# A change to a kernel

A Trainium2 kernel in raw Bass. Each change is traced through the code before it is run; then its result is given, and at the end why.

## The inputs

From the reference program:

~~~python
kernel_name = 'mk_gnn_resnorm_d2_gnn_r8_c708e9'
~~~

The reference program's inputs, by name, type and shape:

~~~text
x: float32 [12500, 128]
src: int32 [200000]
dst: int32 [200000]
edge_attr3_1x32: float32 [200000, 1, 32]
edge_type_5: int32 [200000]
edge_weight1: float32 [200000, 1]
L0_gnn_w1: float32 [640, 128]
L0_gnn_b1: float32 [640]
L0_gnn_g1: float32 [128]
L0_gnn_be1: float32 [128]
L0_gnn_w2: float32 [640, 128]
L0_gnn_b2: float32 [640]
L0_gnn_g2: float32 [128]
L0_gnn_be2: float32 [128]
L1_gnn_W_in: float32 [128, 128]
L1_gnn_Wf1: float32 [32, 128]
L1_gnn_bf1: float32 [128]
L1_gnn_Wf2: float32 [128, 128]
L1_gnn_bf2: float32 [128]
L1_gnn_Wo1: float32 [128, 128]
L1_gnn_bo1: float32 [128]
L1_gnn_Wo2: float32 [128, 128]
L1_gnn_bo2: float32 [128]
~~~

## The kernel

This version passes the check below. Parts that the changes do not touch are left out, as marked.

~~~python
import numpy as np
import concourse.bass as bass
from concourse import mybir
from contextlib import ExitStack
N, E, D, T, RBF = 12500, 200000, 128, 5, 32
EPS = 1e-5
P = 128
TD = T * D
WINDOW = 128
GROUP_TILES = 4
GROUP_EDGES = GROUP_TILES * P
HALF_TILES = 2 * GROUP_TILES
ITER_TILES = 2 * HALF_TILES
COLS_HALF = HALF_TILES * P
ITERS = -(-E // (ITER_TILES * P))
HALVES = 2 * ITERS + 2
TILES = ITERS * ITER_TILES
GATHER_SLOTS = 4
PAIRS = ITERS // 2
MSG_SLOTS = 4
MSG_COLS = 16 * 512
COLS = TILES + GATHER_SLOTS * HALF_TILES
GROUPS = TILES // GROUP_TILES
RANGE_PARTS = GROUPS // GROUP_TILES
BLOCKS = -(-N // P)
NPAD = BLOCKS * P
WIDE = 512
WIDE_STEPS = -(-N // WIDE)
CHUNKS = -(-NPAD // WIDE)
NBUF = CHUNKS * WIDE
X_PARTS = 5
X_COLS = N // X_PARTS
BN_CHUNK = 500
SLOTS = 6
OUT_SLOTS = 8
TRANS_ITERS = BLOCKS // SLOTS
LOOP4Y = (CHUNKS - 1) // 4
LOOP8Y = (CHUNKS - 1) // OUT_SLOTS
STORE_LAG = 5
POOL_CHUNKS = CHUNKS - 3
HIGH = BLOCKS
HOT = GROUP_TILES * HIGH
ROW = D + 16
STEP_SLOTS = 8
HOT_SLOTS = 4
FIRST_ITERS = 56
GROUPS_IN = [FIRST_ITERS * GROUP_TILES, GROUPS - FIRST_ITERS * GROUP_TILES]
STEPS_IN = [g + BLOCKS - 1 for g in GROUPS_IN]
BESIDE = ITERS - FIRST_ITERS - 1
CHUNKS_IN = CHUNKS - 1
CHUNK_ITERS = ITERS - CHUNKS_IN
FIRST_STEPS = BESIDE * STEP_SLOTS
STEPS = FIRST_STEPS + STEPS_IN[1]
STEP_LOOPS = (STEPS_IN[1] - 2) // STEP_SLOTS
STEP_COLS = STEPS + 7
FAR = 1.0e6
EXP_LN_SET = 6
assert ITERS % 2 == 0 and FIRST_ITERS % 2 == 0 and CHUNK_ITERS % 2 == 0
assert X_COLS * X_PARTS == N and X_COLS % BN_CHUNK == 0 and GROUPS % 4 == 0
assert FIRST_STEPS >= STEPS_IN[0] and FIRST_STEPS <= WIDE and HOT <= WIDE and 4 * LOOP4Y == OUT_SLOTS * LOOP8Y == CHUNKS - 1
def gnn_program(nc, dram, out):
    f32, bf16, i32, i16 = mybir.dt.float32, mybir.dt.bfloat16, mybir.dt.int32, mybir.dt.int16
    ALU, ACT, AX = mybir.AluOpType, mybir.ActivationFunctionType, mybir.AxisListType
    ds = bass.ds
    ctx = ExitStack()
    with ctx:
        def sb(name, shape, dt=f32):
            return ctx.enter_context(nc.sbuf_tensor(name, shape, dt))
        def pb(name, shape):
            return ctx.enter_context(nc.psum_tensor(name, shape, f32))
        def sem(name):
            return ctx.enter_context(nc.semaphore(name))
        table = [nc.dram_tensor(f"messages_{i}", (NPAD, TD), f32).ap() for i in range(2)]
        htable = nc.dram_tensor("h_in", (NBUF, D), f32).ap()
        x1_rows = nc.dram_tensor("x1_rows", (CHUNKS * P, WIDE), f32).ap()
        sorted_rows = nc.dram_tensor("sorted_rows", (TILES * P, ROW), f32).ap()
        dst_rows = nc.dram_tensor("dst_rows", (RANGE_PARTS + 1, 4 * GROUP_EDGES), i16).ap()
        base_dram = nc.dram_tensor("group_base", (RANGE_PARTS, 4), i32).ap()
        span_dram = nc.dram_tensor("group_span", (RANGE_PARTS, 4), i32).ap()
        buf_x = sb("buf_x", [P, NBUF])
        buf_a = sb("buf_a", [P, NBUF])
        src_idx = sb("src_idx", [P, COLS], i32)
        msg_idx = sb("msg_idx", [P, COLS], i32)
        dst_local = sb("dst_local", [P, COLS])
        cutoff = sb("cutoff", [P, COLS])
        base_row = sb("base_row", [1, GROUPS + 4], i32)
        base_bc = sb("base_bc", [P, GROUPS], i32)
        span_bc = sb("span_bc", [P, GROUPS], i32)
        flag_f = sb("flag_f", [P, 1])
        flag_i = sb("flag_i", [P, 1], i32)
        idx_stage = sb("idx_stage", [P, GATHER_SLOTS, HALF_TILES], i32)
        edge_rows = sb("edge_rows", [P, 2 * HALF_TILES * ROW])
        onehot = sb("onehot", [P, 2, HALF_TILES, WINDOW])
        work = sb("work", [P, 10 * WIDE])
        x_onehot = sb("x_onehot", [P, GROUP_TILES, WIDE])
        x_rem = sb("x_rem", [P, GROUP_TILES])
        h_stage = sb("h_stage", [P, 2, P])
        ones_d = sb("ones_d", [P, P])
        iota_f = sb("iota_f", [P, WIDE])
        part_i = sb("part_i", [P, 1], i32)
        part_f = sb("part_f", [P, 1])
        w_types = [sb(f"w_types_{i}", [P, TD]) for i in range(2)]
        b_types = [sb(f"b_types_{i}", [P, TD]) for i in range(2)]
        gamma = [sb(f"gamma_{i}", [P, 1]) for i in range(2)]
        beta = [sb(f"beta_{i}", [P, 1]) for i in range(2)]
        w_in = sb("w_in", [P, D])
        ident = sb("ident", [P, P])
        wf1 = sb("wf1", [RBF + 1, D])
        wf2 = sb("wf2", [P, D])
        biases = sb("biases", [1, 2, D])
        bias_rest = sb("bias_rest", [1, 2, 2, D])
        bias_parts = sb("bias_parts", [1, 3, 2, D], bf16)
        bias_rows = sb("bias_rows", [3, 2, D], bf16)
        ones_rows = sb("ones_rows", [3, P], bf16)
        filter_bias = sb("filter_bias", [P, D])
        biased = sb("biased", [P, WIDE])
        cut_stage = sb("cut_stage", [P, 2, HALF_TILES])
        wo1 = sb("wo1", [P, D])
        bo1 = sb("bo1", [P, 1])
        wo2 = sb("wo2", [P, D])
        src_high = sb("src_high", [P, COLS], bf16)
        earlier = sb("earlier", [P, P], bf16)
        ones_b = sb("ones_b", [P, P], bf16)
        first_place = sb("first_place", [P, 2, HOT])
        block_end = sb("block_end", [P, 2])
        block_end_i = sb("block_end_i", [P, 1], i32)
        beyond_blocks = sb("beyond_blocks", [P, 1])
        bn_mv = sb("bn_mv", [P, 2])
        bn_scale = sb("bn_scale", [P, 1])
        bn_shift = sb("bn_shift", [P, 1])
        bn_tmp = sb("bn_tmp", [P, 2])
        eps_col = sb("eps_col", [P, 1])
        zero_col = sb("zero_col", [P, 1])
        half_col = sb("half_col", [P, 1])
        bn_cols = [first_place[:, 0, 0:N // BN_CHUNK * 6], work[:, 0:N // BN_CHUNK * 6]]
        bn_raw = [c.rearrange("p (c s) -> p c s", s=6) for c in bn_cols]
        ln_cols = msg_idx[:, 0:OUT_SLOTS * 40].bitcast(f32)
        ln_raw = ln_cols[:, 0:OUT_SLOTS * 24].rearrange("p (c s) -> p c s", s=6)
        ln_mv = ln_cols[:, OUT_SLOTS * 24:OUT_SLOTS * 32].rearrange("p (c s) -> p c s", s=2)
        ln_log, ln_rstd = (ln_cols[:, OUT_SLOTS * (32 + 4 * i):OUT_SLOTS * (36 + 4 * i)] for i in range(2))
        half_cols = HALF_TILES * D
        gathered = [[c.rearrange("p (t n) -> p t n", t=HALF_TILES) for c in (
            edge_rows[:, 0:half_cols], edge_rows[:, half_cols:2 * half_cols],
            spare[:, at:at + half_cols], spare[:, at + half_cols:at + 2 * half_cols])]
            for spare, at in ((buf_x, 0), (buf_a, 3 * WIDE))]
        msg_halves = [c[:, h * HALF_TILES * ROW:(h + 1) * HALF_TILES * ROW].rearrange("p (t n) -> p t n", t=HALF_TILES)
                      for c in (edge_rows, buf_a[:, MSG_COLS:MSG_COLS + 2 * HALF_TILES * ROW]) for h in range(2)]
        out_rows = work[:, 0:SLOTS * TD].rearrange("p (q n) -> p q n", q=SLOTS)
        stage5 = work[:, :].rearrange("p (a j n) -> p a j n", a=5, j=2)
        abs_z, relu_z, log_z, soft = (stage5[:, a] for a in range(4))
        soft_halves = [stage5[:, 3], stage5[:, 2]]
        high_hot = work[:, SLOTS * TD:SLOTS * TD + 2 * HOT].bitcast(bf16).rearrange("p (h j n) -> p h j n", h=2, j=2)
        picked = work[:, 3 * WIDE:3 * WIDE + 2 * HOT].rearrange("p (j n) -> p j n", j=2)
        lanes = work[:, 3 * WIDE + 2 * HOT:3 * WIDE + 4 * HOT].rearrange("p (j n) -> p j n", j=2)
        lane_counts = first_place[:, 1, :].bitcast(bf16).rearrange("p (i n) -> p i n", i=2)
        place_stage = work[:, SLOTS * TD + 3 * HOT:SLOTS * TD + 3 * HOT + 2 * HALF_TILES].rearrange("p (h t) -> p h t", h=2)
        x1_stage = buf_a[:, 2 * WIDE:3 * WIDE]
        rows_in = buf_a[:, 2 * WIDE:2 * WIDE + STEP_SLOTS * GROUP_TILES * ROW].rearrange("p (q t n) -> p q t n", q=STEP_SLOTS, t=GROUP_TILES)
        x_in, squares, centred = (work[:, i * WIDE:(i + 1) * WIDE] for i in range(3))
        square_sum, sd, rstd = (buf_a[:, 10432 + 8 * i:10436 + 8 * i] for i in range(3))
        h_rows = buf_a[:, 8 * WIDE:9 * WIDE]
        y_rows = [c[:, i * WIDE:(i + 1) * WIDE] for c in (edge_rows, onehot[:, :, :, :].rearrange("p h t n -> p (h t n)"))
                  for i in range(4)]
        dst_bc = buf_a[:, 0:COLS_HALF].bitcast(i16).rearrange("p (h n) -> p h n", h=2)
        h_edge = buf_a[:, 6144:7168].rearrange("p (j n) -> p j n", j=2)
        h_win = buf_a[:, 7168:7680].rearrange("p (h j n) -> p h j n", h=2, j=2)
        x_dst = buf_a[:, 7680:8192]
        x_h = buf_a[:, 5632:5632 + P]
        places = msg_idx
        f_sb = buf_a[0:RBF + 1, 10496:10496 + 4 * GROUP_EDGES].rearrange("p (h j n) -> p h j n", h=2, j=2)
        spread = onehot[:, :, :, :].rearrange("p h t n -> p h (t n)")
        step_hot = [work[:, i * WIDE:(i + 1) * WIDE].rearrange("p (t n) -> p t n", t=GROUP_TILES) for i in (2, 3, 8, 9)]
        window_at = dst_local[:, 0:STEP_COLS]
        step_group = dst_local[0:1, STEP_COLS:2 * STEP_COLS].bitcast(i32)
        step_column = src_high[0:1, 0:2 * STEP_COLS].bitcast(i32)
        x1_in = buf_a[:, 12 * WIDE:16 * WIDE].rearrange("p (q n) -> p q n", q=4)
        spare_hots = [x_onehot[:, 2 * i:2 * i + 2, :].rearrange("p a (t n) -> p (a t) n", n=WINDOW) for i in range(2)]
        hots = [onehot[:, 0], onehot[:, 1]] + spare_hots
        dst_groups = buf_a[0:RANGE_PARTS, 0:4 * GROUP_EDGES].bitcast(i32).rearrange("p (g n) -> p g n", g=4)
        dst_short = buf_a[0:RANGE_PARTS, 4 * GROUP_EDGES:6 * GROUP_EDGES].bitcast(i16)
        dst_tiles = onehot[:, :, :, :].rearrange("p h t n -> p (h t n)")[:, 0:COLS].bitcast(i32)
        src_split = onehot[:, :, :, :].rearrange("p h t n -> p (h t n)")[:, 0:COLS].bitcast(i32)
        type_tiles = edge_rows[:, 0:COLS].bitcast(i32)
        block_counts = [x_onehot[:, i, 0:HOT] for i in range(2)]
        block_ends, end_column = x_onehot[:, 2, 0:HOT], x_onehot[:, 3, 0:HIGH]
        step_reached = x_onehot[:, 3, HIGH:HIGH + (STEPS + 2) // 2].bitcast(bf16)
        iota_i = x_onehot[:, 0, :].bitcast(i32)
        range_f = x_onehot[0:RANGE_PARTS, 1, 0:8].rearrange("p (a g) -> p a g", a=2)
        range_i = x_onehot[0:RANGE_PARTS, 1, 8:16].bitcast(i32).rearrange("p (a g) -> p a g", a=2)
        off_f = x_onehot[0:RANGE_PARTS, 1, 16:24].rearrange("p (a g) -> p a g", a=2)
        limits = x_onehot[0:RANGE_PARTS, 1, 24:27]
        banks = pb("banks", [P, 8 * WIDE])
        ps_a = [banks[:, 2 * i * WIDE:2 * (i + 1) * WIDE] for i in range(3)]
        ps_b = [banks[:, (4 + i) * WIDE:(5 + i) * WIDE] for i in range(4)]
        ps_z = [ps_a[0][:, j * WIDE:(j + 1) * WIDE] for j in range(2)]
        ps_w = [ps_a[1][:, j * WIDE:(j + 1) * WIDE] for j in range(2)]
        ps_sums = [[bank[:, j * WINDOW:(j + 1) * WINDOW] for j in range(2)]
                   for bank in (ps_b[0], ps_b[1], ps_b[3], ps_a[0][:, WIDE:2 * WIDE])]
        ps_extra = ps_b[2]
        ps_counts = [ps_b[3][:, 0:HOT], ps_a[1][:, 0:HOT]]
        ps_before = [ps_a[0][:, WIDE:WIDE + HOT], ps_a[1][:, WIDE:WIDE + HOT]]
        ps_steps = [ps_b[2][:, 0:FIRST_STEPS], ps_b[3][:, 0:STEPS_IN[1]]]
        ps_seg = [ps_b[2][:, 0:P], ps_b[0][:, 0:P], ps_b[1][:, 0:P]]
        ps_h, ps_c = ps_b[0:2], ps_b[2:4]
        ps_mean, ps_hrows, ps_xrows = ps_w[0], ps_w[1], ps_b[2]
        ps_iota = ps_a[0][:, 0:WINDOW]
        ps_step_iota = ps_b[3][:, WIDE - P:WIDE]
        s_range_in, s_edges_in, s_const_in = sem("range_in"), sem("edges_in"), sem("const_in")
        s_x_in = [sem(f"x_in_{i}") for i in range(X_PARTS)]
        s_iota, s_setup = sem("iota_made"), sem("setup_step")
        s_short, s_short_out = sem("rows_shortened"), sem("short_rows_out")
        s_range_out, s_range_back = sem("range_stored"), sem("range_back")
        s_parts_in, s_bias_split = sem("bias_rows_in"), sem("bias_split")
        s_bn, s_bn_sd = [sem(f"bn_step_{i}") for i in range(2)], [sem(f"bn_sd_{i}") for i in range(2)]
        s_h_ready = [sem(f"h_ready_{i}") for i in range(2)]
        s_mm_done = [sem(f"transform_done_{i}") for i in range(2)]
        s_row_ready = [sem(f"rows_ready_{i}") for i in range(2)]
        s_row_out = [[sem(f"rows_out_{i}_{q}") for q in range(SLOTS)] for i in range(2)]
        s_clear = [sem(f"acc_cleared_{i}") for i in range(2)]
        s_idx = [sem(f"idx_ready_{i}") for i in range(3)]
        s_gather = [[sem(f"gathered_{h}_{j}") for j in range(2)] for h in range(GATHER_SLOTS)]
        s_onehot = [sem(f"onehot_ready_{i}") for i in range(2)]
        s_agg = [sem(f"agg_ready_{i}") for i in range(2)]
        s_acc = [sem(f"acc_done_{i}") for i in range(2)]
        s_xoh = [sem(f"extra_onehot_{i}") for i in range(3)]
        s_xagg = [sem(f"extra_agg_{i}") for i in range(3)]
        s_xt_in = sem("x_chunk_in")
        s_y, s_mean, s_yc, s_sq, s_sd, s_rsd = (sem(n) for n in (
            "y_done", "mean_ready", "centred", "squares_summed", "sd_done", "sd_inverted"))
        s_rows, s_x1, s_hrow = sem("rows_turned"), sem("x1_done"), sem("h_rows_ready")
# ... lines 231 to 258 left out
        SUMS = 8
        AHEAD = 3
        def scattered(uses):
            return uses * (16 * HALF_TILES)
        RANGE_LINKS = 11
        def turns(engine, first, end, rolled=False):
            if rolled:
                with engine.Fori(first, end) as r:
                    yield r
            else:
                yield from range(first, end)
# ... lines 270 to 288 left out
                def store_messages(n, q):
                    sp.wait_ge(s_row_ready[rnd], n + (1 + SLOT3))
                    sp.dma_start(table[rnd][ds(n * P, P), :], out_rows[:, q, :]).then_inc(s_row_out[rnd][q], 16)
# ... lines 292 to 300 left out
            def load_attributes(h, half):
                sp.dma_start(f_sb[0:RBF, h, :, :], dram["attr"][ds(half * (2 * RBF), 2 * RBF), :]
                             .rearrange("(j r) n -> r j n", j=2)).then_inc(s_f_in[h], 16)
            def load_ends(h, half):
                sp.dma_start(dst_bc[:, h, :], dst_flat[0:1, ds(half * COLS_HALF, COLS_HALF)].broadcast_to([P, COLS_HALF])
                             ).then_inc(s_edge_in[h], 16)
# ... lines 307 to 309 left out
            def load_x(m):
                sp.dma_start(x_in, dram["xT"][:, ds(m * WIDE, WIDE)]).then_inc(s_xt_in, 16)
            def store_chunk(m):
                sp.wait_ge(s_hrow, m + (1 + SLOT2))
                sp.dma_start(htable[ds(m * WIDE, WIDE), :].rearrange("(b p) n -> p b n", p=P),
                             h_rows.rearrange("p (b n) -> p b n", b=4)).then_inc(s_hout, 16)
                sp.wait_ge(s_x1, m + (1 + SLOT2))
                sp.dma_start(x1_rows[ds(m * P, P), :], x1_stage).then_inc(s_x1out, 16)
# ... lines 318 to 325 left out
            def load_windows(h, bases):
                for j in range(2):
                    sp.dma_start(h_win[:, h, j, :], htable[ds(bases[j], WINDOW), :]).then_inc(s_win_in[h], 16)
            def load_bases(r):
                return nc.values_load_multi_w_load_instructions(
                    base_row[0:1, ds(r * 4, 4)], engines=[mybir.EngineType.SP], min_val=0, max_val=N - WINDOW,
                    skip_runtime_bounds_check_because="computed as a minimum with N - WINDOW")[1]
            bases = load_bases(0)
            flag = nc.sync.value_load(flag_i[0:1, 0:1], min_val=0, max_val=1)
            def first_windows():
                for h in range(2):
                    load_windows(h, bases[2 * h:2 * h + 2])
            def last_chunk():
                store_chunk(CHUNKS_IN)
                sp.wait_ge(s_hout, 16 * CHUNKS + 16)
                sp.wait_ge(s_x1out, 16 * CHUNKS + 16)
            def load_steps(k, j, n, used):
                groups = nc.values_load_multi_w_load_instructions(
                    step_group[0:1, ds(k, 4)], engines=[mybir.EngineType.SP], min_val=0,
                    max_val=(GROUPS - 1) * GROUP_EDGES, skip_runtime_bounds_check_because="computed from the sorted places")[1]
                for i in range(n):
                    q = j + i
                    sp.wait_ge(s_seg, used + q)
                    sp.dma_start(rows_in[:, q, :, :].rearrange("p t n -> p (t n)"),
                                 sorted_rows[ds(groups[i], GROUP_EDGES), :].rearrange("(p t) n -> p (t n)", p=P)
                                 ).then_inc(s_step_in[q], 16)
# ... lines 352 to 396 left out
            def load_x1(m):
                sp.dma_start(x1_in[:, m % 4, :], x1_rows[m * P:(m + 1) * P, :]).then_inc(s_x1_in[m % 4], 16)
            def store_rows(m):
                sp.wait_ge(s_fin[m >= POOL_CHUNKS], m + 1 - POOL_CHUNKS * (m >= POOL_CHUNKS))
                sp.dma_start(out[m * WIDE:(m + 1) * WIDE, :].rearrange("(b p) n -> p b n", p=P),
                             y_rows[m % OUT_SLOTS].rearrange("p (b n) -> p b n", b=4)).then_inc(s_fin_out[m % OUT_SLOTS], 16)
# ... lines 403 to 472 left out
            def normalise(q):
                for b in range(4):
                    row, cols = q * 4 + b, y_rows[q][:, b * P:(b + 1) * P]
                    last = nc.gpsimd.tensor_scalar(cols, cols, ln_mv[:, row, 0:1], ln_rstd[:, row:row + 1],
                                                   ALU.subtract, ALU.mult)
                last.then_inc(s_fin[0], 1)
# ... lines 479 to 488 left out
        def _(act):
# ... lines 490 to 494 left out
                def normalised(n, j):
                    act.wait_ge(s_mm_done[rnd], n + 1)
                    nc.scalar.activation(h_stage[:, j % 2, :], feat[:, ds(n * P, P)], ACT.Relu,
                                         bias=bn_shift[:, 0:1], scale=bn_scale[:, 0:1]).then_inc(s_h_ready[rnd], 1)
# ... lines 499 to 556 left out
            def inverse_deviation(steps, q, chunks):
                act.wait_ge(s_ln_mv, steps * 4 + 4 * chunks)
                act.sem_inc(s_ln_turn, 1)
                rows = slice(q * 4, (q + chunks) * 4)
                nc.scalar.activation(ln_log[:, rows], ln_mv[:, rows, 1], ACT.Ln, bias=eps_col[:, 0:1]).then_inc(s_ln, 1)
                act.wait_ge(s_ln, steps + 1)
                act.sem_inc(s_ln_turn, 1)
                nc.scalar.activation(ln_rstd[:, rows], ln_log[:, rows], ACT.Exp, scale=-0.5).then_inc(s_ln, 1)
            def softplus_chunks(r, first):
                for j in range(OUT_SLOTS):
                    m = r * OUT_SLOTS + j
                    out_softplus(m, j % 2)
                    if j % 2 and not (first and j == 1):
                        inverse_deviation(m - 3, (j - 3) % OUT_SLOTS, 2)
            softplus_chunks(0, True)
# ... lines 572 to 577 left out
        def _(dve):
            chain_sem, chain_at = None, 0
            def begin_chain(s, at=0):
                nonlocal chain_sem, chain_at
                chain_sem, chain_at = s, at
            def link(ins):
                nonlocal chain_at
                chain_at += 1
                ins.then_inc(chain_sem, 1)
                dve.wait_ge(chain_sem, chain_at)
# ... lines 588 to 604 left out
            def set_up():
# ... lines 606 to 616 left out
                link(nc.vector.tensor_scalar(src_split, src_idx[:, :], 7, None, ALU.arith_shift_right))
                link(nc.vector.tensor_copy(src_high[:, :], src_split))
                full, rest = divmod(E, P)
                if rest:
# ... lines 621 to 630 left out
                link(nc.vector.memset(ones_rows[:, :], 1.0))
                link(nc.vector.memset(ones_b[:, :], 1.0))
                link(nc.vector.tensor_scalar(earlier[:, :], iota_f[:, 0:P], part_f[:, 0:1], None, ALU.is_gt))
                link(nc.vector.tensor_scalar(beyond_blocks[:, :], part_f[:, :], float(BLOCKS), float(2 * STEPS),
# ... lines 635 to 645 left out
            def node_stats(rnd, feat, c):
                nc.vector.bn_stats(bn_raw[rnd][:, ds(c, 1), :].rearrange("p o s -> p (o s)"),
                                   feat[:, ds(c * BN_CHUNK, BN_CHUNK)]).then_inc(s_bn[rnd], 1)
# ... lines 649 to 662 left out
                def add_bias(n, q, stored):
                    dve.wait_ge(s_mm_done[rnd], n + (1 + SLOT2))
                    dve.wait_ge(s_row_out[rnd][q], stored)
                    nc.vector.tensor_tensor(out_rows[:, q, :], ps_a[q % 3][:, 0:TD], b_types[rnd][:, :],
                                            ALU.add).then_inc(s_row_ready[rnd], 1)
# ... lines 668 to 672 left out
            def stage_indices(p, half, slot):
                rows = msg_idx if p < 2 else places
                nc.vector.tensor_copy(idx_stage[:, slot, :], rows[:, ds(half * HALF_TILES, HALF_TILES)]).then_inc(s_idx[p], 1)
            def build_onehot(p, half, slot):
                shape = [P, HALF_TILES, WINDOW]
                nc.vector.tensor_tensor(
                    hots[slot], ps_iota.unsqueeze(1).broadcast_to(shape),
                    dst_local[:, ds(half * HALF_TILES, HALF_TILES)].unsqueeze(2).broadcast_to(shape),
                    ALU.is_equal).then_inc(s_onehot[p], 1)
            def build_high(p, it, h):
                shape = [P, HALF_TILES, HIGH]
                nc.vector.tensor_tensor(
                    high_hot[:, h, :, :].rearrange("p j (t n) -> p (j t) n", t=GROUP_TILES),
                    ps_iota[:, 0:HIGH].unsqueeze(1).broadcast_to(shape),
                    src_high[:, ds(it * ITER_TILES + h * HALF_TILES, HALF_TILES)].unsqueeze(2).broadcast_to(shape),
                    ALU.is_equal).then_inc(s_hot[p], 1)
            def count_lanes(k, h, j, i):
                dve.wait_ge(s_hot[0], k + 1)
                dve.wait_ge(s_count, k * 2 + (j + 1))
                nc.vector.tensor_tensor(lane_counts[:, i, :], lane_counts[:, i, :], high_hot[:, h, j, :], ALU.add
                                        ).then_inc(s_count, 1)
            def load_lanes(i):
                if i:
                    dve.wait_ge(s_picked, 2 * FIRST_ITERS)
                nc.vector.tensor_copy(lanes[:, 0, :], first_place[:, i, :]).then_inc(s_passed, 1)
            def pair_lanes(k, h, i):
                dve.wait_ge(s_hot[1], k + 1)
                dve.wait_ge(s_passed, k + (i + 1))
                nc.vector.tensor_tensor(lanes[:, 1, :], lanes[:, 0, :], high_hot[:, h, 0, :], ALU.add).then_inc(s_paired, 1)
            def pick_places(k, h):
                dve.wait_ge(s_paired, k + 1)
                dve.wait_ge(s_placed, k + SLOT2)
                nc.vector.tensor_tensor(picked, lanes, high_hot[:, h, :, :], ALU.mult).then_inc(s_picked, 1)
            def pass_lanes(k, h):
                dve.wait_ge(s_picked, k + 1)
                nc.vector.tensor_tensor(lanes[:, 0, :], lanes[:, 1, :], high_hot[:, h, 1, :], ALU.add).then_inc(s_passed, 1)
            def add_places(k, h):
                dve.wait_ge(s_picked, k + 1)
                dve.wait_ge(s_placed_out, k + 1)
                nc.vector.tensor_reduce(place_stage[:, h, :].rearrange("p (j t) -> p j t", j=2),
                                        picked.rearrange("p j (t n) -> p j t n", t=GROUP_TILES), AX.X,
                                        ALU.add).then_inc(s_placed, 1)
            def keep_places(it, h, k):
                dve.wait_ge(s_placed, k + (1 + SLOT2))
                nc.vector.tensor_copy(places[:, ds(it * ITER_TILES + h * HALF_TILES, HALF_TILES)], place_stage[:, h, :]
                                      ).then_inc(s_placed_out, 1)
            def keep_counts():
                begin_chain(s_first)
                dve.wait_ge(s_closed, 2)
                for i in range(2):
                    link(nc.vector.tensor_copy(block_counts[i].rearrange("p (n t) -> p n t", t=GROUP_TILES),
                                               ps_counts[i].rearrange("p (t n) -> p n t", t=GROUP_TILES)))
                    link(nc.vector.tensor_copy(first_place[:, i, :], ps_before[i]))
# ... lines 726 to 747 left out
            def steps_reached():
                begin_chain(s_reached)
                for i in range(2):
                    n = (FIRST_STEPS, STEPS_IN[1])[i]
                    link(nc.vector.tensor_scalar(step_reached[:, i * FIRST_STEPS:i * FIRST_STEPS + n], iota_f[:, 0:n],
                                                 block_end[:, i:i + 1], None, ALU.is_ge))
# ... lines 754 to 768 left out
            def accumulate(p, acc, r, h, j, bases, slot):
                g = r * 4 + (2 * h + j)
                dve.wait_ge(s_agg[p], r * 2 + (h + 1))
                dve.wait_ge(s_acc[p], g + SUMS)
                at = acc[:, ds(bases[2 * h + j], WINDOW)]
                nc.vector.tensor_tensor(at, at, ps_sums[slot][j], ALU.add).then_inc(s_acc[p], 1)
            def beyond_window(p, acc, r, h):
                for j in range(2):
# ... lines 777 to 788 left out
                    with dve.Fori(0, WIDE_STEPS) as b:
# ... lines 790 to 798 left out
                        at = acc[:, ds(b * WIDE, WIDE)]
                        nc.vector.tensor_tensor(at, at, ps_extra[:, :], ALU.add)
                    nc.vector.drain()
            def load_bases(r):
                return nc.values_load_multi_w_load_instructions(
                    base_row[0:1, ds(r * 4, 4)], engines=[mybir.EngineType.DVE], min_val=0, max_val=N - WINDOW,
                    skip_runtime_bounds_check_because="computed as a minimum with N - WINDOW")[1]
            def y_chunk(m):
                dve.wait_ge(s_xt_in, m * 16 + 16)
                chunk = buf_x[:, ds(m * WIDE, WIDE)]
                nc.vector.scalar_tensor_tensor(out=chunk, in0=x_in, scalar=2.0, in1=chunk, op0=ALU.mult,
                                               op1=ALU.add).then_inc(s_y, 1)
            def centre(m):
                dve.wait_ge(s_mean, m + 1)
                dve.wait_ge(s_rows, m + SLOT2)
                nc.vector.tensor_tensor(centred, buf_x[:, ds(m * WIDE, WIDE)], ps_mean, ALU.subtract).then_inc(s_yc, 1)
# ... lines 815 to 852 left out
            def round_loop(p, acc, first, end, i, beyond):
                for r2 in turns(dve, first // 2, end // 2, beyond):
                    for u in range(2):
                        r = r2 * 2 + u
                        bases = load_bases(r)
                        for h in range(2):
                            round_half(p, acc, r, u, h, i, bases, beyond)
            def hots_ahead(p):
                for half in range(1, AHEAD):
                    build_onehot(p, half, half)
            def count_beyond():
                round_loop(0, buf_a, 0, FIRST_ITERS, 0, True)
                round_loop(0, buf_a, FIRST_ITERS, ITERS, 1, True)
                dve.wait_ge(s_acc[0], GROUPS + SUMS)
                with dve.Fori(0, CHUNKS_IN) as c:
                    node_stats(1, buf_a, c)
# ... lines 869 to 891 left out
            def chunk_step(r, u, first):
                m = r - CHUNK_ITERS
                bases = load_bases(r)
                if not first:
                    scale_rows(m - 1)
                dve.wait_ge(s_acc[1], r * 4 + SUMS)
# ... lines 898 to 946 left out
            def soft_half(k, h):
                for j in range(2):
                    dve.wait_ge(s_act, k * 6 + (6 + j))
                    nc.vector.scalar_tensor_tensor(out=soft_halves[h][:, j, :], in0=ps_z[j], scalar=0.0,
                                                   in1=abs_z[:, j, :], op0=ALU.max, op1=ALU.add).then_inc(s_soft, 1)
            def spread_half(it, h):
                dve.wait_ge(s_edge_in[h], it * 16 + 16)
                for j in range(2):
                    nc.vector.tensor_scalar(spread[:, h, j * WIDE:(j + 1) * WIDE], dst_bc[:, h, j * WIDE:(j + 1) * WIDE],
                                            part_f[:, 0:1], None, ALU.is_equal).then_inc(s_spread, 1)
            def stage_cutoff(it, h):
                nc.vector.tensor_copy(cut_stage[:, h, :],
                                      cutoff[:, ds(it * ITER_TILES + h * HALF_TILES, HALF_TILES)]).then_inc(s_cut, 1)
# ... lines 960 to 981 left out
                            tile = slice(t * D, (t + 1) * D)
                            at = h_edge[:, ds(j, 1), tile].rearrange("p o n -> p (o n)")
                            cut = cut_stage[:, h, ds(j * GROUP_TILES + t, 1)]
                            last = nc.vector.scalar_tensor_tensor(out=at, in0=ps_w[0][:, tile], scalar=cut, in1=at,
                                                                  op0=ALU.mult, op1=ALU.add)
                        last.then_inc(s_xadd, 1)
                    nc.vector.drain()
            def step_onehot(k, q, loaded):
                shape = [P, GROUP_TILES, P]
                dve.wait_ge(s_step_in[q], loaded)
                dve.wait_ge(s_seg, k + 1 + (STEP_SLOTS - HOT_SLOTS))
                nc.vector.scalar_tensor_tensor(
                    out=step_hot[q % HOT_SLOTS], in0=rows_in[:, q, :, D:D + 1].broadcast_to(shape),
                    scalar=window_at[:, ds(k, 1)], in1=ps_step_iota.unsqueeze(1).broadcast_to(shape),
                    op0=ALU.subtract, op1=ALU.is_equal).then_inc(s_step_hot, 1)
            def load_columns(k):
                return nc.values_load_multi_w_load_instructions(
                    step_column[0:1, ds(k, 4)], engines=[mybir.EngineType.DVE], min_val=0, max_val=NPAD - P,
                    skip_runtime_bounds_check_because="computed from the sorted places")[1]
            def add_segment(k, q, column, bank):
                dve.wait_ge(s_seg, k + (1 + STEP_SLOTS))
                dve.wait_ge(s_added, k + SLOT2)
                at = buf_x[:, ds(column, P)]
                nc.vector.tensor_tensor(at, at, ps_seg[bank], ALU.add).then_inc(s_added, 1)
            def convolution_step(r, u, uses, beyond, adding=False, last_turn=False):
                for h in range(2):
                    k = r * 2 + h
                    if adding:
                        turn = r - (FIRST_ITERS + 1)
                        columns = load_columns(turn * STEP_SLOTS + 4 * h)
                    def add_step(i):
                        q = 4 * h + i
                        n = turn * STEP_SLOTS + q
                        if not last_turn or q + 2 < STEP_SLOTS:
                            step_onehot(n + 2, (q + 2) % STEP_SLOTS, turn * 16 + 16 * ((q + 2) // STEP_SLOTS + 1))
                        add_segment(n, q, columns[i], 0)
                    spread_half(r + h, 1 - h)
                    if adding:
                        add_step(0)
                    dve.wait_ge(s_hcopy, k * 2 + ((2 + SLOT2) if beyond else SLOT2))
                    stage_cutoff(r + h, 1 - h)
                    if adding:
                        add_step(1)
                    if beyond:
                        spread_beyond(r, h)
                    dve.wait_ge(s_cut, k + 4)
                    messages = msg_halves[2 * u + h]
                    if uses is not None:
                        dve.wait_ge(s_scat[2 * u + h], scattered(uses))
                    stage_indices(2, k, 2 * u + h)
                    nc.vector.tensor_copy(messages[:, :, D],
                                          src_idx[:, ds(r * ITER_TILES + h * HALF_TILES, HALF_TILES)]).then_inc(s_tagged, 1)
                    soft_half(k + 1, 1 - h)
                    dve.wait_ge(s_w, k + 1)
                    for j in range(2):
                        dve.wait_ge(s_msg, k * 2 + (j + SLOT2))
                        tiles = "p (t n) -> p t n"
                        in_tiles = biased.rearrange(tiles, t=GROUP_TILES)
                        nc.vector.tensor_tensor(in_tiles, ps_w[j].rearrange(tiles, t=GROUP_TILES),
                                                filter_bias[:, :].unsqueeze(1).broadcast_to([P, GROUP_TILES, D]),
                                                ALU.add).then_inc(s_biased, 1)
                        dve.wait_ge(s_biased, k * 2 + (j + 1))
                        dve.wait_ge(s_hcopy, k * 2 + (j + 1 + SLOT2))
                        nc.vector.tensor_tensor(messages[:, j * GROUP_TILES:(j + 1) * GROUP_TILES, 0:D], in_tiles,
                                                h_edge[:, j, :].rearrange(tiles, t=GROUP_TILES), ALU.mult
                                                ).then_inc(s_msg, 1)
                        if adding:
                            add_step(2 + j)
            scale_rows(CHUNKS_IN - 1)
            dve.wait_ge(s_acc[1], GROUPS + SUMS)
            y_chunk(CHUNKS_IN)
            stage_cutoff(0, 0)
            dve.wait_ge(s_cut, 2)
            spread_half(0, 0)
            centre(CHUNKS_IN)
            for c in (edge_rows, buf_a[:, MSG_COLS:MSG_COLS + 2 * HALF_TILES * ROW]):
                nc.vector.memset(c.rearrange("p (t n) -> p t n", n=ROW)[:, :, D:ROW], 0.0).then_inc(s_cut, 1)
            scale_rows(CHUNKS_IN)
            soft_half(0, 0)
            dve.wait_ge(s_cut, 4)
            dve.wait_ge(s_placed_out, 2 * ITERS + SLOT2)
            dve.wait_ge(s_zeroed, CHUNKS)
            def convolution(beyond):
                convolution_step(0, 0, None, beyond)
                nc.vector.tensor_copy(ps_step_iota, iota_f[:, 0:P]).then_inc(s_cleared, 1)
                steps_reached()
                step_table()
                dve.wait_ge(s_cleared, 1)
                convolution_step(1, 1, None, beyond)
                for r2 in turns(dve, 1, FIRST_ITERS // 2, beyond):
                    for u in range(2):
                        convolution_step(r2 * 2 + u, u, r2, beyond)
                convolution_step(FIRST_ITERS, 0, FIRST_ITERS // 2, beyond)
                step_onehot(0, 0, 16)
                step_onehot(1, 1, 16)
                convolution_step(FIRST_ITERS + 1, 1, FIRST_ITERS // 2, beyond, True)
                for r2 in turns(dve, FIRST_ITERS // 2 + 1, PAIRS - 1, beyond):
                    for u in range(2):
                        convolution_step(r2 * 2 + u, u, r2, beyond, True)
                convolution_step(ITERS - 2, 0, PAIRS - 1, beyond, True)
                convolution_step(ITERS - 1, 1, PAIRS - 1, beyond, True, True)
            with dve.If(flag > 0):
                convolution(True)
            with dve.Else():
                convolution(False)
            def last_steps(k, q, loaded, columns, more):
                if more:
                    step_onehot(k + 2, (q + 2) % STEP_SLOTS, loaded + 16 * ((q + 2) // STEP_SLOTS + 1))
                add_segment(k, q, columns[q % 4], 1 + q % 2)
            for q in range(2):
                step_onehot(FIRST_STEPS + q, q, BESIDE * 16 + 16)
            for r in turns(dve, 0, STEP_LOOPS):
                for q in range(STEP_SLOTS):
                    k = r * STEP_SLOTS + (FIRST_STEPS + q)
                    if q % 4 == 0:
                        columns = load_columns(k)
                    last_steps(k, q, r * 16 + BESIDE * 16, columns, True)
            for k in range(FIRST_STEPS + STEP_LOOPS * STEP_SLOTS, STEPS):
                if k % 4 == 0:
                    columns = load_columns(k)
                last_steps(k, k % STEP_SLOTS, k // STEP_SLOTS * 16, columns, k + 2 < STEPS)
            def out_soft(m, s):
                dve.wait_ge(s_fact, m * 4 + 5)
                nc.vector.tensor_tensor(soft[:, s, :], log_z[:, s, :], relu_z[:, s, :], ALU.add).then_inc(s_fsoft, 1)
            def add_x1(m, q, loaded, stored):
                dve.wait_ge(s_fo, m + (1 + SLOT2))
                dve.wait_ge(s_x1_in[q % 4], loaded)
                dve.wait_ge(s_fin_out[q], stored)
                nc.vector.tensor_tensor(y_rows[q], ps_w[q % 2], x1_in[:, q % 4, :], ALU.add).then_inc(s_fy, 1)
            def row_statistics(m, q):
                dve.wait_ge(s_fy, m + (1 + SLOT2))
                for b in range(4):
                    nc.vector.bn_stats(ln_raw[:, q * 4 + b, :], y_rows[q][:, b * P:(b + 1) * P]).then_inc(s_fst, 1)
                dve.wait_ge(s_fst, m * 4 + 4)
                dve.sem_inc(s_ln_turn, 1)
                for b in range(4):
                    nc.vector.bn_aggr(ln_mv[:, q * 4 + b, :], ln_raw[:, q * 4 + b, :]).then_inc(s_ln_mv, 1)
            def output_step(m, q, loaded, stored, more):
                if more:
                    out_soft(m + 1, 1 - q % 2)
                add_x1(m, q, loaded, stored)
                row_statistics(m, q)
            out_soft(0, 0)
            with dve.Fori(0, LOOP8Y) as r:
                for q in range(OUT_SLOTS):
                    output_step(r * OUT_SLOTS + q, q, r * 32 + 16 * (q // 4 + 1), r * 16 + 16, True)
            output_step(CHUNKS - 1, 0, 32 * LOOP8Y + 16, 16 * LOOP8Y + 16, False)
            for m in range(POOL_CHUNKS, CHUNKS):
                dve.wait_ge(s_ln, m // 2 * 2 + 2)
                for b in range(4):
                    row, cols = m % OUT_SLOTS * 4 + b, y_rows[m % OUT_SLOTS][:, b * P:(b + 1) * P]
                    last = nc.vector.tensor_scalar(cols, cols, ln_mv[:, row, 0:1], ln_rstd[:, row:row + 1],
                                                   ALU.subtract, ALU.mult)
                last.then_inc(s_fin[1], 1)
        @block.tensor
        def _(pe):
            for rnd in range(2):
                pe.sem_inc(s_mm_done[rnd], SLOT2)
                pe.sem_inc(s_row_ready[rnd], SLOT3)
                for q in range(SLOTS):
                    pe.sem_inc(s_row_out[rnd][q], 16)
            for p in range(2):
                pe.sem_inc(s_acc[p], SUMS)
            for s in [s_hout, s_x1out] + s_fin_out:
                pe.sem_inc(s, 16)
            for s in (s_yc, s_sd, s_rsd, s_rows, s_x1, s_hrow, s_soft, s_fsoft, s_msg, s_hcopy,
                      s_fz, s_fo, s_fy, s_added, s_placed, s_placed_out):
                pe.sem_inc(s, SLOT2)
            for s in (s_act, s_fact, s_xagg[2], s_xadd, s_count):
                pe.sem_inc(s, 1)
            pe.sem_inc(s_seg, STEP_SLOTS)
            pe.wait_ge(s_const_in, 18 * 16)
            def transform(rnd):
                def transform_block(n, j):
                    pe.wait_ge(s_h_ready[rnd], n + 1)
                    pe.wait_ge(s_row_ready[rnd], n + 1)
                    nc.tensor.matmul(ps_a[j % 3][:, 0:WIDE], h_stage[:, j % 2, :], w_types[rnd][:, 0:WIDE],
                                     start=True, stop=True)
                    nc.tensor.matmul(ps_a[j % 3][:, WIDE:TD], h_stage[:, j % 2, :], w_types[rnd][:, WIDE:TD],
                                     start=True, stop=True).then_inc(s_mm_done[rnd], 1)
                with pe.Fori(0, TRANS_ITERS) as r:
                    for j in range(SLOTS):
                        transform_block(r * SLOTS + j, j)
                for n in range(TRANS_ITERS * SLOTS, BLOCKS):
                    transform_block(n, n)
            def aggregate(p, r2, u, h, beyond, between=None):
                r = r2 * 2 + u
                slot = 2 * u + h
                rows_in_slot = gathered[p][slot]
                hot = hots[h if beyond else slot]
                for j in range(2):
                    if j and between:
                        between()
                    g = r * 4 + (2 * h + j)
                    pe.wait_ge(s_gather[2 * u + h][j], r2 * (16 * GROUP_TILES) + 16 * GROUP_TILES * (1 + p * PAIRS))
                    pe.wait_ge(s_onehot[p], r * 2 + (h + 1))
                    if j == 0:
                        pe.wait_ge(s_acc[p], g + 2)
                    for t in range(GROUP_TILES):
                        last = nc.tensor.matmul(ps_sums[slot][j], rows_in_slot[:, j * GROUP_TILES + t, :], hot[:, j * GROUP_TILES + t, :],
                                                start=(t == 0), stop=(t == GROUP_TILES - 1))
                last.then_inc(s_agg[p], 1)
                if beyond:
                    for j in range(2):
                        g = r * 4 + (2 * h + j)
                        with pe.Fori(0, WIDE_STEPS) as b:
                            pe.wait_ge(s_xoh[p], g * WIDE_STEPS + b + 1)
                            for t in range(GROUP_TILES):
                                last = nc.tensor.matmul(ps_extra[:, :], rows_in_slot[:, j * GROUP_TILES + t, :], x_onehot[:, t, :],
                                                        start=(t == 0), stop=(t == GROUP_TILES - 1))
                            last.then_inc(s_xagg[p], 1)
            def mean(m):
                pe.wait_ge(s_y, m + 1)
                pe.wait_ge(s_yc, m + SLOT2)
                nc.tensor.matmul(ps_mean, ones_d[:, :], buf_x[:, ds(m * WIDE, WIDE)], start=True, stop=True
                                 ).then_inc(s_mean, 1)
            def rows(m):
                pe.wait_ge(s_yc, m + (1 + SLOT2))
                pe.wait_ge(s_hrow, m + SLOT2)
                pe.wait_ge(s_x1, m + SLOT2)
                for b in range(4):
                    tile = slice(b * P, (b + 1) * P)
                    nc.tensor.matmul(ps_hrows[:, tile], centred[:, tile], w_in[:, :], start=True, stop=True)
                    last = nc.tensor.matmul(ps_xrows[:, tile], centred[:, tile], ident[:, :], start=True, stop=True)
                last.then_inc(s_rows, 1)
            def round_loop(p, first, end, beyond):
                for r2 in turns(pe, first // 2, end // 2, beyond):
                    for u in range(2):
                        for h in range(2):
                            aggregate(p, r2, u, h, beyond)
            def count_round(beyond):
                round_loop(0, 0, ITERS, beyond)
                pe.wait_ge(s_count, 4 * ITERS + 1)
                pe.wait_ge(s_acc[0], GROUPS + SUMS)
                for i in range(2):
                    nc.tensor.matmul(ps_counts[i], ones_b[:, :], lane_counts[:, i, :], start=True, stop=True)
                    nc.tensor.matmul(ps_before[i], earlier[:, :], lane_counts[:, i, :], start=True, stop=True
                                     ).then_inc(s_closed, 1)
            def rank_beyond():
                round_loop(1, 0, ITERS, True)
                with pe.Fori(0, CHUNKS_IN) as m:
                    mean(m)
                    rows(m)
            def rank_round():
                round_loop(1, 0, CHUNK_ITERS, False)
                for r2 in turns(pe, CHUNK_ITERS // 2, PAIRS):
                    for u in range(2):
                        aggregate(1, r2, u, 0, False, lambda: mean(r2 * 2 + (u - CHUNK_ITERS)))
                        aggregate(1, r2, u, 1, False, lambda: rows(r2 * 2 + (u - CHUNK_ITERS)))
            for rnd in range(2):
                transform(rnd)
                if rnd == 0:
                    pe.wait_ge(s_setup, RANGE_LINKS + 21)
                    pe.wait_ge(s_parts_in, 48)
                    flag = nc.tensor.value_load(flag_i[0:1, 0:1], min_val=0, max_val=1)
                with pe.If(flag > 0):
                    if rnd == 0:
                        count_round(True)
                    else:
                        rank_beyond()
                with pe.Else():
                    if rnd == 0:
                        count_round(False)
                    else:
                        rank_round()
            mean(CHUNKS_IN)
            rows(CHUNKS_IN)
            def filter_in(k, h, f_count):
                for j in range(2):
                    pe.wait_ge(s_f_in[h], f_count)
                    pe.wait_ge(s_soft, k * 2 + (j - 1 + SLOT2))
                    nc.tensor.matmul(ps_z[j], wf1[:, :], f_sb[:, h, j, :], start=True, stop=True).then_inc(s_z, 1)
            pe.wait_ge(s_cut, 1)
            filter_in(0, 0, 16)
            def sum_segment(k, q, bank):
                pe.wait_ge(s_step_hot, k + 1)
                pe.wait_ge(s_added, k + (1 if bank else 2))
                for t in range(GROUP_TILES):
                    last = nc.tensor.matmul(ps_seg[bank], rows_in[:, q, t, 0:D], step_hot[q % HOT_SLOTS][:, t, :],
                                            start=(t == 0), stop=(t == GROUP_TILES - 1))
                last.then_inc(s_seg, 1)
            def convolution_step(r, beyond, adding):
                for h in range(2):
                    k = r * 2 + h
                    filter_in(k + 1, 1 - h, (r + h) * 16 + 16)
                    if adding:
                        turn = r - (FIRST_ITERS + 1)
                        sum_segment(turn * STEP_SLOTS + 4 * h, 4 * h, 0)
                    for j in range(2):
                        pe.wait_ge(s_win_in[h], r * 32 + 32)
                        pe.wait_ge(s_spread, k * 2 + (j + 1))
                        pe.wait_ge(s_hcopy, k * 2 + (j + 1))
                        for t in range(GROUP_TILES):
                            tile = slice(t * P, (t + 1) * P)
                            last = nc.tensor.matmul(ps_h[j][:, tile], spread[:, h, j * WIDE + t * P:j * WIDE + (t + 1) * P],
                                                    h_win[:, h, j, :], start=True, stop=True)
                    last.then_inc(s_hexp, 1)
                    if adding:
                        sum_segment(turn * STEP_SLOTS + (4 * h + 1), 4 * h + 1, 0)
                    if beyond:
                        with pe.Fori(0, 2) as j:
                            with pe.Fori(0, BLOCKS) as b:
                                step = (k * 2 + j) * BLOCKS + b
                                pe.wait_ge(s_msg, k * 2 + (SLOT2 - 1))
                                pe.wait_ge(s_xh_in, step * 16 + 16)
                                pe.wait_ge(s_xoh[2], step + 1)
                                pe.wait_ge(s_xadd, step + 1)
                                for t in range(GROUP_TILES):
                                    tile = slice(t * P, (t + 1) * P)
                                    last = nc.tensor.matmul(ps_w[0][:, tile], x_onehot[:, 0, tile], x_h, start=True,
                                                            stop=True)
                                last.then_inc(s_xagg[2], 1)
                    for j in range(2):
                        pe.wait_ge(s_soft, k * 2 + (j + 1 + SLOT2))
                        pe.wait_ge(s_msg, k * 2 + (j - 1 + SLOT2))
                        if beyond:
                            pe.wait_ge(s_xadd, (k * 2 + 2) * BLOCKS + 1)
                        for t in range(GROUP_TILES):
                            last = nc.tensor.matmul(ps_w[j][:, t * D:(t + 1) * D], soft_halves[h][:, j, t * P:(t + 1) * P],
                                                    wf2[:, :], start=True, stop=True)
                    last.then_inc(s_w, 1)
                    if adding:
                        for j in range(2):
                            sum_segment(turn * STEP_SLOTS + (4 * h + 2 + j), 4 * h + 2 + j, 0)
            def convolution(beyond):
                convolution_step(0, beyond, False)
                pe.wait_ge(s_reached, 2)
                for i in range(2):
                    n = (FIRST_STEPS, STEPS_IN[1])[i]
                    nc.tensor.matmul(ps_steps[i], ones_b[:, :], step_reached[:, i * FIRST_STEPS:i * FIRST_STEPS + n],
                                     start=True, stop=True).then_inc(s_steps, 1)
                for r in turns(pe, 1, FIRST_ITERS + 1, beyond):
                    convolution_step(r, beyond, False)
                for r in turns(pe, FIRST_ITERS + 1, ITERS, beyond):
                    convolution_step(r, beyond, True)
            with pe.If(flag > 0):
                convolution(True)
            with pe.Else():
                convolution(False)
            pe.wait_ge(s_hcopy, 4 * ITERS + SLOT2)
            pe.wait_ge(s_biased, 4 * ITERS)
            for r in turns(pe, 0, STEP_LOOPS):
                for q in range(STEP_SLOTS):
                    sum_segment(r * STEP_SLOTS + (FIRST_STEPS + q), q, 1 + q % 2)
            for k in range(FIRST_STEPS + STEP_LOOPS * STEP_SLOTS, STEPS):
                sum_segment(k, k % STEP_SLOTS, 1 + k % 2)
            pe.wait_ge(s_added, STEPS + SLOT2)
            def out_z(m, s):
                pe.wait_ge(s_fsoft, m + 1)
                nc.tensor.matmul(ps_z[s], wo1[:, :], buf_x[:, ds(m * WIDE, WIDE)], start=True, stop=True).then_inc(s_fz, 1)
            def out_rows_sum(m, s):
                pe.wait_ge(s_fy, m + 1)
                nc.tensor.matmul(ps_w[s], ones_rows[:, :], bias_rows[:, 1, :].unsqueeze(1).broadcast_to([3, 4, D]),
                                 start=True, stop=False)
                pe.wait_ge(s_fsoft, m + (1 + SLOT2))
                for t in range(4):
                    tile = slice(t * P, (t + 1) * P)
                    last = nc.tensor.matmul(ps_w[s][:, tile], soft[:, s, tile], wo2[:, :], start=False, stop=(t == 3))
                last.then_inc(s_fo, 1)
            def output_step(m, j):
                s = j % 2
                if j + 1 < CHUNKS:
                    out_z(m + 1, 1 - s)
                out_rows_sum(m, s)
            out_z(0, 0)
            with pe.Fori(0, LOOP4Y) as r:
                for j in range(4):
                    output_step(r * 4 + j, j)
            output_step(CHUNKS - 1, CHUNKS - 1)
def kernel(**inputs):
    import concourse.bacc as bacc
    from concourse.bass_utils import run_bass_kernel_spmd
    def tiles(name, padding=0):
        a = np.asarray(inputs[name]).reshape(E)
        return np.ascontiguousarray(np.pad(a, (0, COLS * P - E), constant_values=padding).reshape(COLS, P).T)
    x = np.pad(np.asarray(inputs["x"]), ((0, NBUF - N), (0, 0)))
    dst = np.asarray(inputs["dst"])
    attr = np.pad(np.asarray(inputs["edge_attr3_1x32"]).reshape(E, RBF), ((0, HALVES * 2 * GROUP_EDGES - E), (0, 0)))
    arrays = {
        "xT": np.ascontiguousarray(x.T),
        "src": tiles("src", NPAD - 1), "dst": tiles("dst"), "etype": tiles("edge_type_5"), "cutoff": tiles("edge_weight1"),
        "dst_groups": np.pad(dst, (0, GROUPS * GROUP_EDGES - E), mode="edge").reshape(RANGE_PARTS, 4 * GROUP_EDGES),
        "src_groups": np.pad(np.asarray(inputs["src"]), (0, GROUPS * GROUP_EDGES - E), constant_values=NPAD - 1
                             ).reshape(RANGE_PARTS, 4 * GROUP_EDGES),
        "first_w": np.array([[3.0 ** (P // 2 - p), 2 * 3.0 ** (P // 2 - p)] for p in range(P)], np.float32),
        "attr": np.ascontiguousarray(attr.reshape(HALVES, 2, GROUP_EDGES, RBF).transpose(0, 1, 3, 2)
                                     ).reshape(HALVES * 2 * RBF, GROUP_EDGES),
# ... lines 1369 to 1379 left out
    dram = {n: nc.dram_tensor(f"in_{n}", a.shape, mybir.dt.from_np(a.dtype), kind="ExternalInput").ap()
            for n, a in arrays.items()}
    out = nc.dram_tensor("out", (NBUF, D), mybir.dt.float32, kind="ExternalOutput").ap()
# ... lines 1383 to 1386 left out
~~~

## The check

Each version is built for the chip and then run in the instruction-level simulator with its race detector on. The run must end, and the outputs must be finite and agree with the reference within bounds. A version can fail by a data race, a semaphore race, a deadlock, NaN or inf, wrong values, a read of memory that it has not written, or a refusal by the build. The simulator fills memory that was never written with NaN and refuses most reads of bytes that still belong to an earlier tile.

## Change 1, to the kernel above

~~~diff
--- before.py
+++ after.py
@@ -42,6 +42,7 @@
 HOT = GROUP_TILES * HIGH
 ROW = D + 16
 STEP_SLOTS = 8
+WARM_MATMULS = 6
 HOT_SLOTS = 4
 FIRST_ITERS = 56
 GROUPS_IN = [FIRST_ITERS * GROUP_TILES, GROUPS - FIRST_ITERS * GROUP_TILES]
@@ -1164,6 +1165,9 @@
                         transform_block(r * SLOTS + j, j)
                 for n in range(TRANS_ITERS * SLOTS, BLOCKS):
                     transform_block(n, n)
+            def keep_warm():
+                for _ in range(WARM_MATMULS):
+                    nc.tensor.matmul(ps_extra[:, :], ones_b[:, :], src_high[:, 0:WIDE], start=True, stop=True)
             def aggregate(p, r2, u, h, beyond, between=None):
                 r = r2 * 2 + u
                 slot = 2 * u + h
@@ -1180,6 +1184,8 @@
                     for t in range(GROUP_TILES):
                         last = nc.tensor.matmul(ps_sums[slot][j], rows_in_slot[:, j * GROUP_TILES + t, :], hot[:, j * GROUP_TILES + t, :],
                                                 start=(t == 0), stop=(t == GROUP_TILES - 1))
+                    if not beyond and not between:
+                        keep_warm()
                 last.then_inc(s_agg[p], 1)
                 if beyond:
                     for j in range(2):
~~~

### Trace

1. The diff in order:
 - Hunk 1 adds the constant `WARM_MATMULS = 6`.
 - Hunk 2 adds `keep_warm()`: six PE matmuls into `ps_extra[:, :]`, with stationary `ones_b[:, :]` and moving `src_high[:, 0:WIDE]`, both flags set, no wait and no increment.
 - Hunk 3 calls it inside the `for j` loop of `aggregate`, after the four sums, if `not beyond and not between`. It touches bank 6, `ones_b` and `src_high`.

2. Operand legality. `ones_b` is [128,128] bf16 and `src_high[:, 0:512]` is [128,512] bf16, both in SBUF. The output is 512 fp32 columns of `ps_b[2] = banks[:, 6*512:7*512]`, exactly one 2 KiB bank. The Trainium skill's PSUM page limits a matmul to one bank, and 512 fp32 fits. No SBUF or PSUM is allocated, so there is no space sum.

3. When it runs. `ITERS` = ceil(200000/2048) = 98. `count_round(False)` runs r = 0..97, with h = 0,1 and j = 0,1, giving 12 extra matmuls per aggregate. `rank_round` calls `round_loop(1, 0, CHUNK_ITERS, False)` with `CHUNKS` = 25 and `CHUNK_ITERS` = 98 - 24 = 74, so r = 0..73. For r = 74..97 a lambda is passed and the call is skipped. With the flag set, `beyond` is True and nothing is added.

4. Is the increment moved to the wrong matmul? `last` is bound by the `t` loop; `keep_warm` binds no name outside itself. `last.then_inc(s_agg[p], 1)` therefore still lands on the j = 1, t = 3 sum, ahead of the second six warm matmuls. The skill says matmuls complete in program order, so the earlier sums in `ps_sums[slot]` are complete when `s_agg` rises. The count remains one per aggregate.

5. Can DVE reading `ps_sums` collide with a warm write? The slots use `ps_b[0]`, `ps_b[1]`, `ps_b[3]` and the second half of `ps_a[0]`: banks 4, 5, 7 and 1. `ps_iota` is in bank 0, `ps_counts` in 7 and 2, `ps_before` in 1 and 3. Transforms use `ps_a`, banks 0 to 5. None is bank 6.

6. Who else owns bank 6? `ps_extra` is read by `beyond_window`, whose summing belongs to the beyond branch. `ps_xrows` is first written by `rows(0)` at r = 74, h = 1, on the same PE after the last warm matmul at r = 73. Its readers follow `s_rows`, set by that later matmul. `ps_steps[0]` and `ps_seg[0]` are PE outputs of the convolution, later still. `ps_c` names banks 6 and 7, but no printed line uses it; parts of the ACT and DVE bodies are left out, and nothing printed places such a use in the count or rank rounds.

7. Does the flag pair damage an open accumulation? `start=True` clears written bits only in the warm matmul's own bank, bank 6. The sums open and close in banks 4, 5, 7 and 1, with t = 3 already stopped. Later `ps_xrows`, `ps_steps` and `ps_seg` groups begin with `start=True`, so the leftover data never reaches a result.

8. Are `src_high` and `ones_b` written before the first read? `set_up` has `link(nc.vector.tensor_copy(src_high[:, :], src_split))` and `link(nc.vector.memset(ones_b[:, :], 1.0))`. `link` increments and then makes DVE wait. Before the round PE does `pe.wait_ge(s_setup, RANGE_LINKS + 21)`; where the chain starts is left out. Independently, each `aggregate` waits `s_onehot[p] >= r*2 + (h+1)`, which `build_onehot` raises on DVE. That hot reads `dst_local`, prepared by the setup, so the linked writes precede it if the hots follow `set_up`, as the names and the printed order indicate. All 128 partitions and 1600 columns are written, with values src >> 7 at most 97, finite.

9. Is `src_high` overwritten while warm matmuls read it? `build_high` only reads it. `step_column = src_high[0:1, 0:2 * STEP_COLS]` aliases columns 0..1199 of partition 0 (`STEP_COLS` = 593 + 7 = 600), which overlaps 0..511. Its writer is `step_table`, called after `steps_reached()` inside `convolution`; its body is left out. Already before that, DVE's `scale_rows` and `soft_half(0, 0)` and the `mean`-fed `centre(CHUNKS_IN)` wait on `s_mean >= 25`, raised by a PE matmul issued after r = 97. In-order completion puts every warm read, ending at r = 73, before it.

10. Do the neighbours on PE stall? The added matmuls wait on nothing, so no cycle can form; they only lengthen PE time. Round 0's last ones precede `pe.wait_ge(s_count, 4 * ITERS + 1)`, whose increments do not depend on them.

11. The riskiest access is the read of `src_high` against its reuse as `step_column`; `dve.wait_ge(s_mean, m + 1)` in `centre(CHUNKS_IN)` closes it. The other is the scratch bank 6, shared with `ps_xrows`, closed by PE order and `s_rows`. Nothing traced fails, so the forecast is a pass, with a small remainder for unseen users of bank 6.

Verdict before the run: it passes the check (chance of passing: 93 in 100).

### Result

The version passed the check. It also gave the right result on a Trainium2 chip.

## Why change 1 passed

A near version failed with a data race:

~~~text
PsumBankConflict: PSUM bank conflict (core 0): Activation READ(banks) and the earlier PE WRITE(banks) both use PSUM bank 6, partitions 0-31, and nothing orders them: the earlier instruction is PE instruction #7325 and engine Activation is only synchronized with PE instructions through #7315.
Prior Instruction I-71795 :  PE Matmult out=[dt.float32@banks_set+3072:[[4096, 128], [1, 512]]] in=[dt.bfloat16@src_high_set:[[1600, 128], [1, 512]], dt.bfloat16@ones_b_set:[[128, 128], [1, 128]]] start_tensor_calc=True stop_tensor_calc=True tile_size=(128, 128) tile_position=(0, 0) 
[cut]
~~~

From that version to this one:

~~~diff
--- before.py
+++ after.py
@@ -1185,5 +1185,5 @@
                         last = nc.tensor.matmul(ps_sums[slot][j], rows_in_slot[:, j * GROUP_TILES + t, :], hot[:, j * GROUP_TILES + t, :],
                                                 start=(t == 0), stop=(t == GROUP_TILES - 1))
-                    if not beyond:
+                    if not beyond and not between:
                         keep_warm()
                 last.then_inc(s_agg[p], 1)
~~~

The warm matmuls write `ps_extra`, which is `ps_b[2]`, bank 6 of `banks` (start column 6*512 = 3072). The same bank is `ps_xrows`, which `rows(m)` fills. The place most likely to break is therefore the interleaved phase r = 74..97, where `rows` runs as `between`.

The line that keeps it right is `if not beyond and not between:`. The last warm matmul is at r = 73, and the first `rows` comes later on the same PE queue, in r = 74, h = 1. The Trainium skill states that matmuls complete in program order, so a reader released by `s_rows` follows every warm write.

With `if not beyond:` alone, the h = 1 call runs `rows`, then four sums of j = 1, then six warm matmuls, with no wait on the reader of `ps_xrows`. The message names the warm operands, `src_high_set` and `ones_b_set`, at `banks_set+3072`, against an Activation read of bank 6. Activation was synchronized only through #7315; 7315 + 4 + 6 = 7325, so #7315 is likely the last matmul of `rows`, which increments `s_rows`.

The rule comes from the message and the skill's PSUM page: two engines on one bank and quadrant need an order between them. `ps_xrows` could also be overwritten before it is read (values not run).

The trace in hindsight. The forecast was right. Step 6 decided it: the last warm write at r = 73 precedes the first `rows` at r = 74 on PE, and readers follow `s_rows`. Step 3 supplied the bounds.

Step 9 is false where it says "`scale_rows` and `soft_half(0, 0)` and the `mean`-fed `centre(CHUNKS_IN)` wait on `s_mean >= 25`": `soft_half` waits on `s_act`, and the body of `scale_rows` is left out. Of the three, only `centre` shows that wait, and it alone suffices.

Steps 6 and 8 rested partly on left-out lines: unseen users of bank 6 and the start of the setup chain. For the simulated run, the pass settles both, and the chip run gave the right result.

To carry over. When dummy matmuls are added to a scratch PSUM bank, list every alias of that bank and check, for each phase in which they run, that a reader or writer on another engine is ordered against them; PE order alone covers only those released by the increment of a later matmul.
